# A change to a kernel

A Trainium2 kernel in raw Bass. Each change is traced through the code before it is run; then its result is given, and at the end why.

## The inputs

The reference program's inputs, by name, type and shape:

~~~text
x: float32 [1024, 512]
src: int32 [16384]
dst: int32 [16384]
L0_gnn_Wq: float32 [512, 512]
L0_gnn_bq: float32 [512]
L0_gnn_Wk: float32 [512, 512]
L0_gnn_bk: float32 [512]
L0_gnn_Wv: float32 [512, 512]
L0_gnn_bv: float32 [512]
L0_mix_W_in: float32 [512, 512]
L0_mix_b_in: float32 [512]
L0_mix_W_q: float32 [64, 4]
L0_mix_W_k: float32 [64, 4]
L0_mix_W_v: float32 [64, 64]
L0_mix_W_out: float32 [512, 512]
L0_mix_b_out: float32 [512]
L0_ffn_weight: float32 [512, 512]
L0_ffn_bias: float32 [512]
L1_gnn_Wq: float32 [2, 512, 512]
L1_gnn_bq: float32 [2, 512]
L1_gnn_Wk: float32 [2, 512, 512]
L1_gnn_Wv: float32 [2, 512, 512]
L1_gnn_Wo: float32 [2, 512, 512]
L1_gnn_bo: float32 [2, 512]
L1_gnn_W1: float32 [2, 256, 512]
L1_gnn_b1: float32 [2, 256]
L1_gnn_W2: float32 [2, 512, 256]
L1_gnn_b2: float32 [2, 512]
L1_gnn_g1: float32 [2, 512]
L1_gnn_beta1: float32 [2, 512]
L1_gnn_g2: float32 [2, 512]
L1_gnn_beta2: float32 [2, 512]
L1_gnn_ln_g: float32 [512]
L1_gnn_ln_b: float32 [512]
L1_mix_Wqkv: float32 [512, 1536]
L1_mix_Wout: float32 [512, 512]
L1_mix_bout: float32 [512]
L1_ffn_and_w1: float32 [160, 160]
L1_ffn_and_b1: float32 [160]
L1_ffn_and_w2: float32 [160, 160]
L1_ffn_and_b2: float32 [160]
L1_ffn_or_w1: float32 [160, 160]
L1_ffn_or_b1: float32 [160]
L1_ffn_or_w2: float32 [160, 160]
L1_ffn_or_b2: float32 [160]
L1_ffn_xor_w1: float32 [160, 160]
L1_ffn_xor_b1: float32 [160]
L1_ffn_xor_w2: float32 [160, 160]
L1_ffn_xor_b2: float32 [160]
~~~

## The kernel

This version passes the check below. Parts that the changes do not touch are left out, as marked.

~~~python
import numpy as np
import concourse.bass as bass
from concourse import mybir
from contextlib import ExitStack
N = 1024
D = 512
E = 16384
P = 128
TT = N // P
FC = D // P
EC = E // P
H = 8
DH = D // H
R = 4
L = 2
# ... lines 16 to 19 left out
EPS = 1e-5
NO_EDGE = -1e30
NEG = -1e6
MAGIC = 1.5 * 2.0 ** 23
GC = 2
NG = EC // GC
SHIFT = NG
RING = 8
UNITS = H * TT
LAG = 4
LAG0 = 2
# ... lines 31 to 54 left out
BETWEEN = [
    [("kxT", 0), ("v0", 0), ("xmT", 0), ("v0", 1)],
    [("kvT", 0), ("v0", 2), ("mixM", 0), ("v0", 3)],
    [("mixout", 0), ("mixout", 1), ("q0", 0)],
    [("mixout", 2), ("mixout", 3), ("q0", 1)],
    [("q0", 2)],
    [("q0", 3)],
# ... lines 62 to 67 stand in the diff
        for i in range(count):
            jobs.append(((name, i), engines[i % len(engines)]))
    A, V = "act", "dve"
    add("bounds", 1, [V])
    on_act = ("b0", "kq", "uc", "ekt", "kx", "qsT", "kxT", "kvT", "mixM")
    for job in BEFORE_COUNTS:
        jobs.append((job, A if job[0] in on_act else V))
    for t in range(TT):
        jobs.append((("counts", t), A))
        for job in BETWEEN[t]:
            jobs.append((job, A if job[0] in on_act else V))
    add("adjT", TT, [V, A])
    for n in range(TT + LAG0 + 1):
        if n == 7:
            add("wsum", 1, [V])
        if n < TT:
            jobs.append((("score0", n), V))
        if 0 <= n - LAG0 < TT:
# ... lines 86 to 96 stand in the diff
    add("den", 1, [V])
    jobs.extend([(("gv0", 0), V), (("gv0", 1), A)])
    add("zb", 4, [V])
    jobs.extend([(("gv0", 2), V), (("gv0", 3), A)])
    add("mixout1", 4, [V])
    for l in range(L):
        if l:
            add(f"gv{l}", 4, [V, A])
        for step, i in attention_order():
            engine = {"q": V, "k": V, "score": V, "turn": (V, A)[i % 2], "rsum": V, "rsum_bc": V, "agg": A}[step]
            jobs.append(((f"{step}{l}g", i), engine))
        add(f"wo{l}", FC, [V])
        add(f"h{l}", 2, [A])
        add(f"f{l}", FC, [V])
    add("gT", 4, [V])
    add("fT", 2, [V, A])
    add("hid", 2 * HG, [V, A])
    add("y", 2, [V, A])
    add("yT", 2, [V])
    return jobs
JOBS = job_table()
INDEX = {name: j for j, (name, _) in enumerate(JOBS)}
EVAC_COUNT = {}
_seen = {"act": 0, "dve": 0}
for _name, _engine in JOBS:
    _seen[_engine] += 1
    EVAC_COUNT[_name] = _seen[_engine]
COLS = {}
def _col(name, n):
    COLS[name] = (sum(w for _, w in COLS.values()), n)
for _n in ("bq", "bk", "b_in"):
    _col(_n, FC)
for _l in range(L):
# ... lines 130 to 136 left out
WSLOTS = 3
WEIGHTS = [("winT", 2), ("wqT", 0), ("wkT", 1), ("win", 0), ("wout", 1), ("ffn", 0)]
# ... lines 139 to 141 left out
WSLOT = dict(WEIGHTS)
# ... lines 143 to 147 left out
def build(nc, a, out):
# ... lines 149 to 153 left out
    with ctx:
        def sb(name, shape, dt=fp32):
            return ctx.enter_context(nc.sbuf_tensor(name, shape, dt))
        def sem(name):
            return ctx.enter_context(nc.semaphore(name))
        X = sb("X", [P, TT, D])
        xn_at = nc.sbuf_base
        XN = sb("XN", [P, TT, D])
# ... lines 162 to 174 left out
        PT = sb("PT", [P, 12288])
        KS = [KS0, nc.alloc_sbuf_tensor_at("KS1", [P, 2, N], fp32r, offset=pt_at + 4 * 10240)]
        sm_at = nc.sbuf_base
        SM = sb("SM", [P, 2, N])
# ... lines 179 to 188 left out
        mv = sb("mv", [P, TT, 2])
        rstd = sb("rstd", [P, TT])
# ... lines 191 to 193 left out
        tiny = sb("tiny", [P, 4])
# ... lines 195 to 224 left out
        def part(n, rows=P):
# ... lines 226 to 238 left out
        ek = part(256).rearrange("p (t n) -> p t n", t=TT)
        kxT = part(128).rearrange("p (c n) -> p c n", c=FC)
        xmT = part(128).rearrange("p (c n) -> p c n", c=FC)
        hm = part(128).rearrange("p (c n) -> p c n", c=FC)
        kvT = part(128).rearrange("p (c n) -> p c n", c=FC)
        kqT, kx = qz[0:97, 0:N], qz[0:32, N:N + D]
        mixM = QF[0:34, :]
        qsT = BC[:].rearrange("p a b -> p (a b)")[0:34, :]
# ... lines 247 to 252 stand in the diff
        KS1 = PT[:, 8704:8736].rearrange("p (c h) -> p c h", c=FC)
        selh = PT[:, 11392:11904].rearrange("p (c n) -> p c n", c=FC)
        blk = PT[:, 11264:11392]
        hm1 = PT[:, 11904:12032].rearrange("p (c n) -> p c n", c=FC)
        XTR, XTL = split_at("XTR", ag_at, [P, FC, N]), split_at("XTL", qs_at, [P, FC, N])
        WL = [split_at(f"WL{s}", w_at + 4 * FC * D * s, [P, FC, D]) for s in range(WSLOTS)]
        WKR = split_at("WKR", ks_at, [P, FC, D])
        ROUNDED = {"k1": WKR, "v1": WL[0], "q1": WKR, "gv0": WKR}
# ... lines 261 to 282 left out
        flags = ag[:, 576:608].rearrange("p (t j) -> p t j", t=TT)
        ysel = ag[:, 608:656].rearrange("p (t r k) -> p t r k", t=TT, r=2)
        pick = ag[:, 656:680].rearrange("p (t k) -> p t k", t=TT)
        res = ag[:, 688:704].rearrange("p (t r) -> p t r", t=TT)
        act_on = ag[:, 704:712]
        oneh = ag[:, 768:1024].rearrange("p (t r n) -> p t r n", t=TT, r=2)
        sumc = ag[:, 1024:1040].rearrange("p (c t) -> p c t", c=2)
        yk = ag[:, 2048:2096].rearrange("p (t r k) -> p t r k", t=TT, r=2)
        psum_full, dve_evacuated, act_evacuated = sem("psum_full"), sem("dve_evacuated"), sem("act_evacuated")
        w_loaded = [sem(f"w_loaded{s}") for s in range(WSLOTS)]
        row_loaded = [sem(f"row_loaded{s}") for s in range(2)]
        x_loaded = [sem(f"x_loaded{j}") for j in range(4)]
        idx_loaded, cols_loaded, bd_loaded, nib_loaded = (
            sem(n) for n in ("idx_loaded", "cols_loaded", "bd_loaded", "nib_loaded"))
        const_made, bd_cleared, blk_made, i16_made = (
            sem(n) for n in ("const_made", "bd_cleared", "blk_made", "i16_made"))
        pool_link, dve_link = sem("pool_link"), sem("dve_link")
        bounds_made, onehot_ready, onehot_used, mm_bounds = (
            sem(n) for n in ("bounds_made", "onehot_ready", "onehot_used", "minmax_made"))
        sums_made, bnd_made = sem("prefix_sums_made"), sem("bnd_made")
        v_loaded, mixrows_loaded, ones_row_made, x_var, x_std, x_shift_made = (
            sem(n) for n in ("v_loaded", "mixrows_loaded", "ones_row_made", "x_var", "x_std", "x_shift_made"))
        wq_rounded, m_rounded, m0_split, wv_rounded, wv_split, x0_rounded, keys_normed = (
            sem(n) for n in ("wq_rounded", "m_rounded", "m0_split", "wv_rounded", "wv_split", "x0_rounded", "keys_normed"))
        counts_floored, logs_taken, mask_made = sem("counts_floored"), sem("logs_taken"), sem("mask_made")
        negm_made, masked0, probs0 = sem("negm_made"), sem("masked0"), sem("probs0")
# ... lines 309 to 314 stand in the diff
            sem(n) for n in ("probs", "recips", "bn_ready", "state_ready", "act_chunk_ready"))
        q_rounded, q_split, k_rounded, sel_made = (sem(n) for n in ("q_rounded", "q_split", "k_rounded", "sel_made"))
        v0_rounded, q0_rounded, p0_rounded = (sem(n) for n in ("v0_rounded", "q0_rounded", "p0_rounded"))
        xT_rounded, w_rounded, w_split, x_whole, ffn_made, ffn_added, z_cleared = (
            sem(n) for n in ("xT_rounded", "w_rounded", "w_split", "x_whole", "ffn_made", "ffn_added", "z_cleared"))
        m1_rounded, q1_scaled_rounded, q1_scaled_split = (
            sem(n) for n in ("m1_rounded", "q1_scaled_rounded", "q1_scaled_split"))
        hid_ready, stored = sem("features_ready"), sem("stored")
        shift_added, out_summed, nibbles_added, hid_cleared, w1_split, sum_ready = (
            sem(n) for n in ("shift_added", "out_summed", "nibbles_added", "hid_cleared", "w1_split", "sum_coefficients_ready"))
        slot_of = lambda name, i: psum[:, INDEX[(name, i)] % 4, :]
        def evacuated(name, i):
            engine = JOBS[INDEX[(name, i)]][1]
            return (dve_evacuated if engine == "dve" else act_evacuated), EVAC_COUNT[(name, i)]
        def full(eng, name, i):
            eng.wait_ge(psum_full, INDEX[(name, i)] + 1)
            return slot_of(name, i)
        def done(eng, name, i):
            eng.wait_ge(*evacuated(name, i))
        def col(name, c=None):
            at, w = COLS[name]
            return cols[:, at:at + w] if c is None else cols[:, at + c:at + c + 1]
        def wtile(name):
            return W[:, WSLOT[name], :].rearrange("p (k n) -> p k n", k=FC)
        def w_ready(eng, name):
            eng.wait_ge(w_loaded[WSLOT[name]], 16 * W_ROUND[name])
# ... lines 341 to 345 left out
        def turned(eng, copy_out, l, n):
            g = n // 4
            if g >= 2:
                eng.wait_ge(psum_full, INDEX[(f"agg{l}g", g - 2)] + 1)
            else:
                eng.wait_ge(psum_full, INDEX[("mixout1", 3) if l == 0 else ("agg0g", UNITS // 4 - 1)] + 1)
# ... lines 352 to 362 left out
        def _(sp):
# ... lines 364 to 367 left out
            def load_weight(name):
                s = WSLOT[name]
                if W_BEFORE[name]:
                    sp.wait_ge(psum_full, INDEX[LAST_USE[W_BEFORE[name]]] + 1)
# ... lines 372 to 408 left out
        def _(pool):
            links = [0]
            def link(ins):
                links[0] += 1
                ins.then_inc(pool_link, 1)
                pool.wait_ge(pool_link, links[0])
# ... lines 415 to 444 left out
            for i in range(TT + 2):
# ... lines 446 to 449 left out
                if i < TT:
                    done(pool, "adjT", 6)
                    done(pool, "adjT", 7)
                    if i >= 2:
                        pool.wait_ge(masked0, i - 1)
                        pool.wait_ge(mask_made, i - 1)
# ... lines 456 to 462 stand in the diff
            def rest_of_weight(n):
                name = SPLIT_WEIGHTS[n]
                pool.wait_ge(w_rounded, n + 1)
# ... lines 466 to 472 stand in the diff
            link(nc.gpsimd.memset(blk[DH:P, DH:P], 1.0))
            link(head_mask(hm1))
            link(nc.gpsimd.memset(selh, 0.0))
            s4 = selh.rearrange("k c (e m) -> k c e m", e=2)
# ... lines 477 to 479 left out
            for j in range(4):
                done(pool, "xT2", j)
                js = slice(2 * j * P, 2 * (j + 1) * P)
# ... lines 483 to 486 left out
            for t in range(TT):
                nc.gpsimd.tensor_tensor(X[:, t, :], X[:, t, :], row("L1_mix_bout"), ALU.add).then_inc(x1_biased, 1)
# ... lines 489 to 500 left out
            for l in range(L):
                for j in range(H):
                    done(pool, f"q{l}g", j)
                    if j >= 2:
                        pool.wait_ge(psum_full, INDEX[(f"score{l}g", 8 * j - 9)] + 1)
                    pool.wait_ge(q_rounded, H * l + j + 1)
                    nc.gpsimd.tensor_tensor(QS[:, j % 2, 1, :], QF[:], QS[:, j % 2, 0, :].bitcast(fp32),
                                            ALU.subtract).then_inc(q_split, 1)
            pool.wait_ge(psum_full, INDEX[(f"turn{L - 1}g", UNITS - 1)] + 1)
# ... lines 510 to 515 left out
            for t in range(TT):
                nc.gpsimd.tensor_tensor(X[:, t, :], X[:, t, :], row("L1_gnn_ln_b"), ALU.add).then_inc(shift_added, 1)
            pool.wait_ge(shift_added, TT)
            pool.wait_ge(psum_full, INDEX[(f"wo{L - 1}", 3)] + 1)
# ... lines 520 to 524 left out
            link(nc.gpsimd.tensor_scalar(W1r[:], W1s, 1.0, None, ALU.mult))
            nc.gpsimd.tensor_tensor(W1r[64:P, :], W1s[64:P, :], W1r[64:P, :].bitcast(fp32), ALU.subtract).then_inc(w1_split, 1)
        @block.scalar
        def _(act):
            def copy_out(dst, name, i, view=None):
                src = full(act, name, i)
                src = src if view is None else view(src)
                nc.scalar.activation(dst, src, ACT.Copy).then_inc(act_evacuated, 1)
# ... lines 533 to 544 stand in the diff
                nc.scalar.activation(ROUNDED[name][:], wtile(name), ACT.Copy).then_inc(w_rounded, 1)
            act.wait_ge(bd_cleared, 1)
            for at, name in ((0, "mk"), (64, "mq")):
                for e in range(2):
                    dst = bd_flat[e * DH:(e + 1) * DH, at + R * e:at + R * e + 4 * 104].rearrange("p (c x) -> p c x", x=104)[:, :, 0:R]
                    act.dma_start(dst, a[name].unsqueeze(1).broadcast_to([DH, FC, R])).then_inc(bd_loaded, 16)
            for e in range(2):
                act.dma_start(bdv[e * DH:(e + 1) * DH, e * DH:(e + 1) * DH], a["mv"]).then_inc(bd_loaded, 16)
            src = full(act, "wqk", 0)
            nc.scalar.activation(wqkR[:, :, 0:96], src[:, 0:384].rearrange("p (c n) -> p c n", c=FC), ACT.Copy).then_inc(wq_rounded, 1)
            copy_out(bcol, "b0", 0, lambda s: s[0:97, 0:1])
            src = full(act, "wc", 0)
            nc.scalar.activation(wqkR[:, :, 96], src[:, 0:FC], ACT.Copy).then_inc(wq_rounded, 1)
            for hf in range(2):
                half = slice(hf * 4, hf * 4 + 4)
                act.wait_ge(x_var, hf + 1)
                nc.scalar.activation(rstd[:, half], rstd[:, half], ACT.Sqrt).then_inc(x_std, 1)
                act.wait_ge(x_shift_made, hf + 1)
                for t in range(hf * 4, hf * 4 + 4):
                    nc.scalar.activation(XN[:, t, :], X[:, t, :], ACT.Identity, bias=xshift[:, t:t + 1],
                                         scale=rstd[:, t:t + 1]).then_inc(rows_normed, 1)
            for j in range(2):
                src = full(act, "M", j)
                nc.scalar.activation(MR[:, 2 * j:2 * j + 2, :], src.rearrange("p (c n) -> p c n", c=2), ACT.Copy,
                                     scale=float(D) ** -0.5).then_inc(m_rounded, 1)
            act.wait_ge(v_loaded, 16)
            nc.scalar.activation(WVR[:], wv0, ACT.Copy).then_inc(wv_rounded, 1)
            for j in range(4):
                src = full(act, "xT0", j).rearrange("p (c n) -> p c n", c=FC)
                nc.scalar.activation(X0R[:, :, 2 * j * P:2 * (j + 1) * P], src, ACT.Copy).then_inc(x0_rounded, 1)
            src = full(act, "kq", 0)
            done(act, "b0", 0)
            nc.scalar.activation(kqT, src[0:97, :], ACT.Identity, bias=bcol, scale=1.0).then_inc(act_evacuated, 1)
            src = full(act, "uc", 0)
            nc.scalar.activation(ucol, src[:, 0:FC], ACT.Copy, scale=float(D) ** -0.5).then_inc(act_evacuated, 1)
            act.wait_ge(keys_max_ready, 1)
            nc.scalar.activation(kqT[0:32, :], kqT[0:32, :], ACT.Exp, bias=kmax, scale=1.0, accum_out=ksum).then_inc(keys_exp, 1)
            act.wait_ge(queries_shifted, 1)
            nc.scalar.activation(ql, ql, ACT.Exp).then_inc(queries_exp, 1)
# ... lines 584 to 586 left out
            nc.scalar.activation(kx, src[0:32, 0:D], ACT.Copy, scale=krec).then_inc(act_evacuated, 1)
            copy_out(qsT[0:32, :], "qsT", 0, lambda s: s[0:32, :])
            four32 = lambda s: s[:, 0:128].rearrange("p (c n) -> p c n", c=FC)
            for t in range(TT):
                copy_out(MASK[:, t, :], "counts", t)
                for name, i in BETWEEN[t]:
# ... lines 593 to 598 left out
                    elif name == "v0":
                        src = full(act, "v0", i).rearrange("p (t d) -> p t d", t=2)
                        nc.scalar.activation(V0R[:, 2 * i:2 * i + 2, :], src, ACT.Copy).then_inc(v0_rounded, 1)
                    elif name == "q0":
                        src = full(act, "q0", i)
                        done(act, "uc", 0)
                        nc.scalar.activation(Q0R[:, i, :], src, ACT.Identity, bias=ucol[:, i:i + 1],
                                             scale=1.0).then_inc(q0_rounded, 1)
            for i in range(1, TT, 2):
                src = full(act, "adjT", i)
                nc.scalar.activation(adj0[:, i, :], src, ACT.Sign).then_inc(act_evacuated, 1)
            for n in range(TT + LAG0 + 1):
# ... lines 611 to 613 left out
                if n >= 1 and n - 1 < TT:
                    i = n - 1
                    act.wait_ge(masked0, i + 1)
                    nc.scalar.activation(SM[:, i % 2, :], SM[:, i % 2, :], ACT.Exp, bias=nm[:, i:i + 1], scale=-1.0,
                                         accum_out=ls[:, 0, i:i + 1]).then_inc(probs0, 1)
                i = n - LAG0
                if 0 <= i < TT:
                    if i >= 1:
# ... lines 622 to 643 stand in the diff
                act.wait_ge(kneg, j + 5)
                nc.scalar.activation(SM[:, j % 2, :], SM[:, j % 2, :], ACT.Exp).then_inc(kexp, 1)
            act.wait_ge(psum_full, INDEX[("q1", 3)] + 1)
            round_weight(3)
            act.wait_ge(psum_full, INDEX[("mixM1", 1)] + 1)
            for j in range(2):
                src = slot_of("mixM1", j).rearrange("p (t d) -> p t d", t=2)
                nc.scalar.activation(M1R[:, 2 * j:2 * j + 2, :], src, ACT.Copy).then_inc(m1_rounded, 1)
            copy_out(GV[:, 2:4, :], "gv0", 1, lambda s: s.rearrange("p (t d) -> p t d", t=2))
            for j in range(FC):
                done(act, "zb", j)
                nc.scalar.activation(Q1R[:, j, :], QT1[:, j, :], ACT.Copy).then_inc(q1_scaled_rounded, 1)
            copy_out(GV[:, 6:8, :], "gv0", 3, lambda s: s.rearrange("p (t d) -> p t d", t=2))
            for l in range(L):
                for j in (1, 3) if l else ():
                    copy_out(GV[:, 2 * j:2 * j + 2, :], f"gv{l}", j, lambda s: s.rearrange("p (t d) -> p t d", t=2))
                def exp_unit(n):
                    act.wait_ge(*evacuated(f"score{l}g", n))
                    pair, e, t = unit(n)
                    if n % 16 == 0 and n >= 32:
                        act.wait_ge(recips, H // 2 * l + pair - 1)
                    nc.scalar.activation(SMs[n % SMB], SMs[n % SMB], ACT.Exp, bias=nm[:, n % 8:n % 8 + 1], scale=-1.0,
                                         accum_out=ls[:, pair % 2, 2 * t + e:2 * t + e + 1]).then_inc(probs, 1)
# ... lines 667 to 672 left out
                for step, n in attention_order():
                    if step == "q":
                        if n >= 2:
                            act.wait_ge(psum_full, INDEX[(f"score{l}g", 8 * n - 9)] + 1)
                        done(act, f"q{l}g", n)
                        nc.scalar.activation(QS[:, n % 2, 0, :], QF[:], ACT.Copy).then_inc(q_rounded, 1)
                    elif step == "k":
                        if n >= 2:
                            act.wait_ge(psum_full, INDEX[(f"score{l}g", 16 * n - 17)] + 1)
# ... lines 682 to 684 left out
                        nc.scalar.activation(KS[n % 2][:, 0, :], src, ACT.Copy).then_inc(k_rounded, 1)
                    elif step == "score" and n >= 1:
                        exp_until(n - 1)
                    elif step == "turn":
                        exp_until(n)
                        if n % 2 == 1:
                            turned(act, copy_out, l, n)
# ... lines 692 to 709 stand in the diff
                                     scale=sumc[:, 0, t:t + 1]).then_inc(out_summed, 1)
            o_v = out.rearrange("(t p) d -> p t d", p=P)
            act.wait_ge(out_summed, TT)
            act.dma_start(o_v[:, :, 112:D], X[:, :, 112:D]).then_inc(stored, 16)
            copy_out(FT[:, N:2 * N], "fT", 1)
            for i in range(1, 2 * HG, 2):
                src = full(act, "hid", i)
                nc.scalar.activation(HT[0:GU, i // 2, N:2 * N], src[0:GU, :], ACT.Relu).then_inc(act_evacuated, 1)
            copy_out(YS[:, N:2 * N], "y", 1)
            act.wait_ge(nibbles_added, 1)
            act.dma_start(o_v[:, :, 0:112], X[:, :, 0:112]).then_inc(stored, 16)
            act.wait_ge(stored, 32)
        @block.vector
        def _(dve):
            links = [0]
            def link(ins):
                links[0] += 1
# ... lines 727 to 738 stand in the diff
                links[0] += 1
            def stats_of(sources):
                sums = {}
                for t in range(TT + 1):
                    if t < TT:
                        nc.vector.bn_stats(st[:, t, :], sources(t)).then_inc(dve_link, 1)
                        links[0] += 1
                        sums[t] = links[0]
                    if t >= 1:
# ... lines 748 to 770 stand in the diff
            link(nc.vector.tensor_copy(drow_f, idx_i[:, 2 * P:3 * P]))
            nc.vector.tensor_reduce(cmin, drow_f, AX.X, ALU.min)
            link(nc.vector.tensor_reduce(cmax, drow_f, AX.X, ALU.max))
            nc.vector.tensor_copy(cm8[:, 0:8], cmin.broadcast_to([P, 8]))
            nc.vector.tensor_copy(cm8[:, 8:16], cmax.broadcast_to([P, 8])).then_inc(mm_bounds, 1)
            src = full(dve, "bounds", 0)
            nc.vector.tensor_reduce(glow, src[0:8, 0:P].rearrange("p (g c) -> p g c", c=GC), AX.X, ALU.min)
            nc.vector.tensor_reduce(ghigh, src[0:8, P:2 * P].rearrange("p (g c) -> p g c", c=GC), AX.X, ALU.max).then_inc(dve_evacuated, 1)
# ... lines 779 to 789 left out
            nc.vector.tensor_scalar(bnd[:, 2:3], src[0:8, 0:1], float(SHIFT), None, ALU.add).then_inc(dve_evacuated, 1)
# ... lines 791 to 795 left out
            def x_scale(hf):
# ... lines 797 to 799 left out
                nc.vector.scalar_tensor_tensor(xshift[:, half], mv[:, half, 0], -1.0, rstd[:, half],
                                               ALU.mult, ALU.mult).then_inc(x_shift_made, 1)
            for hf in range(2):
# ... lines 803 to 807 left out
                nc.vector.tensor_scalar(rstd[:, half], mv[:, half, 1], EPS, None, ALU.add).then_inc(x_var, 1)
# ... lines 809 to 824 left out
            for j in range(4):
                js = slice(2 * j * P, 2 * (j + 1) * P)
# ... lines 827 to 869 left out
            for t in range(TT):
                first = dve.value_load(bnd_i[t:t + 1, 0:1], min_val=0, max_val=NG - 1)
                end = dve.value_load(bnd_i[t:t + 1, 1:2], min_val=1, max_val=NG)
                before = dve.value_load(bnd_i[t:t + 1, 2:3], min_val=0, max_val=SHIFT + TT * NG)
                with dve.Fori(first, end) as g:
                    at = (g + before) % (RING // GC) * GC
# ... lines 876 to 883 left out
            for i in range(0, TT, 2):
                src = full(dve, "adjT", i)
                nc.vector.tensor_scalar(adj0[:, i, :], src, 1.0, None, ALU.min).then_inc(dve_evacuated, 1)
            for n in range(TT + LAG0 + 1):
                if n == 6:
# ... lines 889 to 891 left out
                    nc.vector.tensor_reduce(tiny[:, 1:2], wfl, AX.X, ALU.add, apply_absolute_value=True).then_inc(wstat, 1)
                if n == 7:
                    src = full(dve, "wsum", 0)
                    nc.vector.tensor_scalar(tiny[:, 2:3], src[:, 0:1], -1.0 / (D * D), None, ALU.mult).then_inc(wmean, 1)
                    nc.vector.tensor_scalar(tiny[:, 3:4], src[:, 1:2], 1.0 / (D * D), None, ALU.mult).then_inc(dve_evacuated, 1)
                if n < TT:
                    src = full(dve, "score0", n)
                    if n >= 2:
                        dve.wait_ge(psum_full, INDEX[("turn0", n - 2)] + 1)
                    else:
                        dve.wait_ge(*evacuated("adjT", 7))
                    nc.vector.scalar_tensor_tensor(SM[:, n % 2, :], src, crow[:, n:n + 1], adj0[:, n, :],
                                                   ALU.add, ALU.mult).then_inc(dve_evacuated, 1)
                    dve.wait_ge(*evacuated("score0", n))
                    dve.wait_ge(negm_made, n + 1)
                    nc.vector.tensor_tensor_reduce(out=SM[:, n % 2, :], in0=SM[:, n % 2, :], in1=negm[:, n % 2, :],
                                                   scale=-1.0, scalar=3e38, op0=ALU.add, op1=ALU.min,
                                                   accum_out=nm[:, n:n + 1]).then_inc(masked0, 1)
                i = n - LAG0
                if 0 <= i < TT:
                    src = full(dve, "turn0", i)
                    dve.wait_ge(p0_rounded, i + 1)
# ... lines 914 to 919 stand in the diff
                    src = full(dve, "attn0", i)
                    nc.vector.scalar_tensor_tensor(X[:, i, :], src[:, 0:D], rl[:, i:i + 1], X[:, i, :],
# ... lines 922 to 936 stand in the diff
                    dve.wait_ge(*evacuated("wsum", 0))
                if j >= 2:
                    dve.wait_ge(ffn_added, j - 1)
                nc.vector.scalar_tensor_tensor(y, src, tiny[:, 3:4], fb, ALU.mult, ALU.add).then_inc(dve_evacuated, 1)
                dve.wait_ge(*evacuated("ffn", j))
# ... lines 942 to 959 stand in the diff
            nc.vector.tensor_tensor(kvT1, src[:, 0:D].rearrange("p (c n) -> p c n", c=FC), blk4, ALU.mult)
            hm8 = hm1.rearrange("p c (h r) -> p c h r", r=R)[:, :, :, 0]
            nc.vector.tensor_tensor(KS1, src[:, D:D + 32].rearrange("p (c h) -> p c h", c=FC), hm8, ALU.mult).then_inc(dve_evacuated, 1)
            for j in range(4):
                if j == 0:
                    dve.wait_ge(psum_full, INDEX[("kv1", 0)] + 1)
                elu1(QT1[:, j, :], "q1", j, 4 + j)
            for j in range(2):
                src = two(full(dve, "mixM1", j))
                dve.wait_ge(m1_rounded, j + 1)
                nc.vector.tensor_tensor(M1L[:, 2 * j:2 * j + 2, :], src, M1R[:, 2 * j:2 * j + 2, :].bitcast(fp32),
                                        ALU.subtract).then_inc(dve_evacuated, 1)
# ... lines 972 to 974 left out
            nc.vector.reciprocal(zT[0:8, :], zT[0:8, :]).then_inc(dve_evacuated, 1)
            copy_out(GV[:, 0:2, :], "gv0", 0, two)
            for j in range(4):
                src = full(dve, "zb", j)
                nc.vector.tensor_tensor(QT1[:, j, :], QT1[:, j, :], src, ALU.mult).then_inc(dve_evacuated, 1)
            for j in range(4):
                dve.wait_ge(q1_scaled_rounded, j + 1)
                nc.vector.tensor_tensor(Q1L[:, j, :], QT1[:, j, :], Q1R[:, j, :].bitcast(fp32), ALU.subtract).then_inc(q1_scaled_split, 1)
            copy_out(GV[:, 4:6, :], "gv0", 2, two)
            dve.wait_ge(x1_biased, TT)
            for j in range(4):
                src = two(full(dve, "mixout1", j))
                nc.vector.tensor_tensor(X[:, 2 * j:2 * j + 2, :], src, X[:, 2 * j:2 * j + 2, :], ALU.add).then_inc(dve_evacuated, 1)
            def branch_and_norm(name, bias, g, be):
                for c in range(FC):
                    src = full(dve, name, c)
                    nc.vector.scalar_tensor_tensor(XT[:, c, :], src, col(bias, c), XT[:, c, :],
                                                   ALU.add, ALU.add).then_inc(dve_evacuated, 1)
# ... lines 993 to 999 left out
            def batchnorm(g, be, c0, c1):
                std(c1, c0)
                scale, shift = bns[:, c0:c1], bns[:, FC + c0:FC + c1]
# ... lines 1003 to 1012 left out
            for l in range(L):
# ... lines 1014 to 1016 left out
                for step, n in attention_order():
# ... lines 1018 to 1029 left out
                    elif step == "score":
# ... lines 1031 to 1035 left out
                        nc.vector.tensor_tensor_reduce(out=SMs[n % SMB], in0=src, in1=MASK[:, unit(n)[2], :],
                                                       scale=-1.0, scalar=-0.1 * NO_EDGE, op0=ALU.add, op1=ALU.min,
# ... lines 1038 to 1073 left out
            for n in range(TT + 3):
                t = n
                if t < TT:
# ... lines 1077 to 1079 left out
                    ins = nc.vector.scalar_tensor_tensor(SM[:, t % 2, 0:D], src, mv[:, t, 0:1], row("L1_gnn_ln_g"),
# ... lines 1081 to 1167 left out
        def _(pe):
            waited = {}
            def wait(s, v):
                if waited.get(id(s), 0) < v:
                    pe.wait_ge(s, v)
                    waited[id(s)] = v
            def begin(name, i):
                j = INDEX[(name, i)]
                if j >= 4:
                    wait(*evacuated(*JOBS[j - 4][0]))
                return slot_of(name, i)
# ... lines 1179 to 1183 left out
            def end(ins):
                ins.then_inc(psum_full, 1)
# ... lines 1186 to 1215 left out
            def split_token_major(name, wr, wl, jobs=range(4)):
                xt = "xT1" if name == "ffn" else "xT2"
                for j in jobs:
                    slot = begin(name, j)
                    need(xt, j)
                    for hf in range(2):
                        ts = slice((2 * j + hf) * P, (2 * j + hf + 1) * P)
                        dst = slot[:, hf * D:(hf + 1) * D]
                        if wl is None:
                            for k in range(FC):
                                mm(dst, XTR[:, k, ts], wr[:, k, :], k == 0, False)
                                last = mm(dst, XTL[:, k, ts], wr[:, k, :], False, k == FC - 1)
                        else:
                            last = parts(dst, lambda k: (XTR[:, k, ts], XTL[:, k, ts]), lambda k: (wr[:, k, :], wl[:, k, :]), FC)
                    end(last)
            def split_weight(name):
                wait(w_split, SPLIT_WEIGHTS.index(name) + 1)
                return ROUNDED[name], WL[WSLOT[name]]
# ... lines 1234 to 1248 stand in the diff
            mm(slot[0:8, 0:P], cm8[:, 0:8], ident[:], True, True)
            end(mm(slot[0:8, P:2 * P], cm8[:, 8:16], ident[:], True, True))
            def mixer_step(name, i):
                slot = begin(name, i)
                if name == "before":
# ... lines 1254 to 1286 left out
                elif name == "xT0":
                    pe.wait_ge(rows_normed, 2 * i + 2)
                    for c in range(FC):
                        for t in (2 * i, 2 * i + 1):
                            at = (2 * c + t % 2) * P
# ... lines 1292 to 1360 left out
            for t in range(TT):
                slot = begin("counts", t)
                first = pe.value_load(bnd_i[t:t + 1, 0:1], min_val=0, max_val=NG - 1)
# ... lines 1364 to 1367 left out
                with pe.Fori(first, end_) as g:
                    at = (g + before) % (RING // GC) * GC
# ... lines 1370 to 1387 left out
            for n in range(TT + LAG0 + 1):
# ... lines 1389 to 1401 left out
                if 0 <= i < TT:
                    slot = begin("turn0", i)
                    pe.wait_ge(probs0, i + 1)
                    for s in range(TT):
                        last = turn(slot[:, s * P:(s + 1) * P], SM[:, i % 2, s * P:(s + 1) * P])
                    end(last)
                i = n - LAG0 - 1
                if i >= 0:
                    slot = begin("attn0", i)
# ... lines 1411 to 1422 stand in the diff
            slot = begin("kv1", 0)
            for c in range(FC):
                cs = slice(c * P, (c + 1) * P)
                for t in range(TT):
                    mm(slot[:, cs], V1[:, t, cs], K1[:, t, cs], t == 0, t == TT - 1)
# ... lines 1428 to 1456 left out
            wait(q1_scaled_split, 4)
# ... lines 1458 to 1476 left out
            def both_heads(l, n):
                pair, _, t = unit(n)
# ... lines 1479 to 1499 left out
            for l in range(L):
# ... lines 1501 to 1505 left out
                for step, n in attention_order():
                    slot = begin(f"{step}{l}g", n)
                    if step == "q":
                        pair, hf = n // 2, n % 2
# ... lines 1510 to 1571 left out
            for i in range(2 * HG):
                slot = begin("hid", i)
                need("fT", i % 2)
                for hf in range(2):
                    at = i % 2 * N + hf * D
                    last = mm(slot[0:GU, hf * D:(hf + 1) * D], W1r[:, i // 2 * GU:(i // 2 + 1) * GU], FT[:, at:at + D], True, True)
                end(last)
            for j in range(2):
# ... lines 1580 to 1582 left out
                for hf in range(2):
                    at = j * N + hf * D
# ... lines 1585 to 1599 left out
    src, dst = g["src"].reshape(EC, P), g["dst"].reshape(EC, P)
# ... lines 1601 to 1638 left out
~~~

## The check

Each version is built for the chip and then run in the instruction-level simulator with its race detector on. The run must end, and the outputs must be finite and agree with the reference within bounds. A version can fail by a data race, a semaphore race, a deadlock, NaN or inf, wrong values, a read of memory that it has not written, or a refusal by the build. The simulator fills memory that was never written with NaN and refuses most reads of bytes that still belong to an earlier tile. The race detector takes semaphore waits and drains, with what follows from them, as order. Queue order serves between TensorE's matmuls and transposes, except in the row-tile case below; on another engine it does not order a compute instruction's write after an earlier compute instruction's read, whatever the distance. It also counts as data races, when nothing orders them, two engines on one PSUM bank and 32-partition quadrant, reads included; two matmuls from different row tiles of one tiling mode into one bank and quadrant; and two Pool instructions in which different Q7 cores both read or both write the same 16 partitions, the cores being counted from each operand's start partition. A wait on an engine's compute instruction covers its earlier compute instructions. Most reads of SBUF or PSUM bytes last written under another tensor's name are refused, padding included.

## Change 1, to the kernel above

~~~diff
--- before.py
+++ after.py
@@ -62,6 +62,9 @@
     [],
     [],
 ]
+AFTER_ATTN0 = [("xT1", 1), ("xT1", 2), ("ffn", 0), ("xT1", 3), ("ffn", 1), ("ffn", 2), ("ffn", 3),
+               ("xT2", 0), ("k1", 0), ("xT2", 1), ("v1", 0), ("k1", 1), ("xT2", 2), ("v1", 1), ("k1", 2),
+               ("xT2", 3), ("v1", 2), ("k1", 3), ("v1", 3)]
 def job_table():
     jobs = []
     def add(name, count, engines):
@@ -86,11 +89,10 @@
             jobs.append((("turn0", n - LAG0), V))
         if n - LAG0 >= 1:
             jobs.append((("attn0", n - LAG0 - 1), V))
-    add("xT1", FC, [V])
-    add("ffn", 4, [V])
-    add("xT2", FC, [V])
-    add("k1", 4, [V])
-    add("v1", 4, [A])
+        if n == TT + LAG0 - 1:
+            jobs.append((("xT1", 0), V))
+    for job in AFTER_ATTN0:
+        jobs.append((job, A if job[0] == "v1" else V))
     add("kv1", 1, [V])
     add("q1", 4, [V])
     add("mixM1", 2, [V])
@@ -247,6 +249,7 @@
         bcol, kmax, ksum, krec = tiny[0:97, 0:1], tiny[0:32, 1:2], tiny[0:32, 2:3], tiny[0:32, 3:4]
         ucol, crow = rl[:, 8:12], bns[:]
         xshift = nm[:]
+        XN1 = PT[:, 4096:8192].rearrange("p (t d) -> p t d", t=TT)
         K1 = PT[:, 0:4096].rearrange("p (t d) -> p t d", t=TT)
         V1 = PT[:, 4096:8192].rearrange("p (t d) -> p t d", t=TT)
         kvT1 = PT[:, 8192:8704].rearrange("p (c n) -> p c n", c=FC)
@@ -309,6 +312,7 @@
         rows_normed, var_ready, std_ready = sem("rows_normed"), sem("var_ready"), sem("std_ready")
         keys_max_ready, keys_exp, queries_shifted, queries_exp, queries_normed = (
             sem(n) for n in ("keys_max_ready", "keys_exp", "queries_shifted", "queries_exp", "queries_normed"))
+        x2_var, x2_std, x2_shift_made = (sem(n) for n in ("x2_var", "x2_std", "x2_shift_made"))
         wstat, wsign, wmean, ffn_row = sem("w_sums"), sem("w_signs"), sem("w_mean"), sem("ffn_row_used")
         kneg, kexp, x1_biased = sem("min_ready"), sem("elu_exp"), sem("x1_biased")
         probs, recips, bn_ready, state_ready, act_chunk_ready = (
@@ -456,7 +460,7 @@
                     nc.gpsimd.tensor_scalar(negm[:, i % 2, :], adj0[:, i, :], -NEG, NEG, ALU.mult, ALU.add).then_inc(negm_made, 1)
                     nc.gpsimd.tensor_scalar(KR[:, i % 2, :], MASK[:, i, :], 1.0, None, ALU.max).then_inc(counts_floored, 1)
                     link(nc.gpsimd.tensor_scalar(MASK[:, i, :], MASK[:, i, :], 0.5, NO_EDGE, ALU.is_lt, ALU.mult))
-            for j in range(4):
+            def add_ffn(j):
                 xs = X[:, 2 * j:2 * j + 2, :]
                 pool.wait_ge(ffn_made, j + 1)
                 nc.gpsimd.tensor_tensor(xs, xs, SM[:, j % 2, :].rearrange("p (t d) -> p t d", t=2), ALU.add).then_inc(ffn_added, 1)
@@ -466,7 +470,11 @@
                 nc.gpsimd.tensor_tensor(WL[WSLOT[name]][:], wtile(name), ROUNDED[name][:].bitcast(fp32),
                                         ALU.subtract).then_inc(w_split, 1)
             rest_of_weight(0)
+            add_ffn(0)
+            add_ffn(1)
+            add_ffn(2)
             rest_of_weight(1)
+            add_ffn(3)
             pool.wait_ge(rows_normed, 3 * TT)
             link(nc.gpsimd.memset(blk, 0.0))
             link(nc.gpsimd.memset(blk[0:DH, 0:DH], 1.0))
@@ -533,12 +541,11 @@
             def take_std(n, c0=0, c1=TT):
                 act.wait_ge(var_ready, n)
                 nc.scalar.activation(rstd[:, c0:c1], rstd[:, c0:c1], ACT.Sqrt).then_inc(std_ready, 1)
-            def round_xT(n):
-                for j in range(4):
-                    src = full(act, f"xT{n}", j).rearrange("p (c n) -> p c n", c=FC)
-                    if n == 2:
-                        act.wait_ge(psum_full, INDEX[("ffn", j)] + 1)
-                    nc.scalar.activation(XTR[:, :, 2 * j * P:2 * (j + 1) * P], src, ACT.Copy).then_inc(xT_rounded, 1)
+            def round_xT(n, j):
+                src = full(act, f"xT{n}", j).rearrange("p (c n) -> p c n", c=FC)
+                if n == 2:
+                    act.wait_ge(psum_full, INDEX[("ffn", j)] + 1)
+                nc.scalar.activation(XTR[:, :, 2 * j * P:2 * (j + 1) * P], src, ACT.Copy).then_inc(xT_rounded, 1)
             def round_weight(n):
                 name = SPLIT_WEIGHTS[n]
                 w_ready(act, name)
@@ -622,22 +629,42 @@
                         act.wait_ge(psum_full, INDEX[("attn0", i - 1)] + 1)
                     src = full(act, "turn0", i)
                     nc.scalar.activation(P0R[:].rearrange("p s n -> p (s n)"), src, ACT.Copy).then_inc(p0_rounded, 1)
-            act.wait_ge(wmean, 1)
-            wf = wtile("ffn")
-            nc.scalar.activation(WL[WSLOT["ffn"]][:], wf, ACT.Sign, bias=tiny[:, 2:3], scale=1.0).then_inc(wsign, 1)
-            take_std(1)
-            round_xT(1)
+                if n == TT:
+                    act.wait_ge(wmean, 1)
+                    wf = wtile("ffn")
+                    nc.scalar.activation(WL[WSLOT["ffn"]][:], wf, ACT.Sign, bias=tiny[:, 2:3], scale=1.0).then_inc(wsign, 1)
+                    take_std(1, 0, 6)
+            round_xT(1, 0)
+            round_xT(1, 1)
+            round_xT(1, 2)
+            take_std(2, 6, TT)
             act.wait_ge(mask_made, TT)
             round_weight(0)
+            round_xT(1, 3)
+            def normalise_pair(j):
+                pair = slice(2 * j, 2 * j + 2)
+                act.wait_ge(x2_var, j + 1)
+                nc.scalar.activation(rstd[:, pair], rstd[:, pair], ACT.Sqrt).then_inc(x2_std, 1)
+                act.wait_ge(x2_shift_made, j + 1)
+                for t in (2 * j, 2 * j + 1):
+                    nc.scalar.activation(XN[:, t, :], X[:, t, :], ACT.Identity, bias=xshift[:, t:t + 1],
+                                         scale=rstd[:, t:t + 1]).then_inc(rows_normed, 1)
+            def elu_exp(j):
+                act.wait_ge(kneg, j + 1)
+                nc.scalar.activation(SM[:, j % 2, :], SM[:, j % 2, :], ACT.Exp).then_inc(kexp, 1)
+            def copy_v1(j):
+                copy_out(V1[:, 2 * j:2 * j + 2, :], "v1", j, lambda s: s.rearrange("p (t d) -> p t d", t=2))
+            normalise_pair(0)
+            round_xT(2, 0)
             act.wait_ge(psum_full, INDEX[("ffn", 3)] + 1)
             round_weight(1)
-            take_std(2)
-            round_xT(2)
-            for j in range(4):
-                act.wait_ge(kneg, j + 1)
-                nc.scalar.activation(SM[:, j % 2, :], SM[:, j % 2, :], ACT.Exp).then_inc(kexp, 1)
-            for j in range(4):
-                copy_out(V1[:, 2 * j:2 * j + 2, :], "v1", j, lambda s: s.rearrange("p (t d) -> p t d", t=2))
+            for j in range(1, 4):
+                normalise_pair(j)
+                round_xT(2, j)
+                elu_exp(j - 1)
+                copy_v1(j - 1)
+            elu_exp(3)
+            copy_v1(3)
             act.wait_ge(psum_full, INDEX[("k1", 3)] + 1)
             round_weight(2)
             for j in range(4):
@@ -692,18 +719,18 @@
                     elif step == "agg":
                         copy_out(AG[:, n // 4, n % 4 * 256:(n % 4 + 1) * 256], f"agg{l}g", n, lambda s: s[:, 0:256])
                 def bn_third_chunk(n):
-                    take_std(2 * n + 3, 0, FC - 1)
+                    take_std(2 * n + 7, 0, FC - 1)
                     act.wait_ge(bn_ready, 2 * n + 1)
                     nc.scalar.activation(XT[:, 2, :], XT[:, 2, :], ACT.Identity, bias=bns[:, 6:7],
                                          scale=bns[:, 2:3]).then_inc(act_chunk_ready, 1)
-                    take_std(2 * n + 4, FC - 1, FC)
+                    take_std(2 * n + 8, FC - 1, FC)
                 bn_third_chunk(2 * l)
                 for c in range(2):
                     src = full(act, f"h{l}", c)
                     nc.scalar.activation(KR[:, c, :], src, ACT.Relu, bias=col(f"gb1{l}", c), scale=1.0).then_inc(act_evacuated, 1)
                 bn_third_chunk(2 * l + 1)
-            take_std(3 + 4 * L)
-            take_std(4 + 4 * L)
+            take_std(7 + 4 * L)
+            take_std(8 + 4 * L)
             act.wait_ge(sum_ready, 1)
             for t in range(TT):
                 nc.scalar.activation(X[:, t, :], X[:, t, :], ACT.Identity, bias=sumc[:, 1, t:t + 1],
@@ -727,12 +754,15 @@
                 ins.then_inc(dve_link, 1)
                 dve.wait_ge(dve_link, links[0])
             rounds = [0]
+            def var(n_cols, first=0):
+                rounds[0] += 1
+                nc.vector.tensor_scalar(rstd[:, first:n_cols], mv[:, first:n_cols, 1], EPS, None, ALU.add).then_inc(var_ready, 1)
+            def inverse(n_cols, first=0):
+                dve.wait_ge(std_ready, rounds[0])
+                link(nc.vector.reciprocal(rstd[:, first:n_cols], rstd[:, first:n_cols]))
             def std(n_cols, first=0):
-                rounds[0] += 1
-                part = rstd[:, first:n_cols]
-                nc.vector.tensor_scalar(part, mv[:, first:n_cols, 1], EPS, None, ALU.add).then_inc(var_ready, 1)
-                dve.wait_ge(std_ready, rounds[0])
-                link(nc.vector.reciprocal(part, part))
+                var(n_cols, first)
+                inverse(n_cols, first)
             def row_stats(t, src):
                 link(nc.vector.bn_stats(st[:, t, :], src))
                 nc.vector.bn_aggr(mv[:, t, :], st[:, t, :]).then_inc(dve_link, 1)
@@ -748,23 +778,20 @@
                         dve.wait_ge(dve_link, sums[t - 1])
                         nc.vector.bn_aggr(mv[:, t - 1, :], st[:, t - 1, :]).then_inc(dve_link, 1)
                         links[0] += 1
-            def normalise():
-                dve.wait_ge(dve_link, links[0])
-                std(TT)
-                for t in range(TT):
-                    nc.vector.tensor_scalar(XN[:, t, :], X[:, t, :], mv[:, t, 0:1], rstd[:, t:t + 1],
+            def normalise(*tiles):
+                for t in tiles:
+                    nc.vector.tensor_scalar(XN1[:, t, :], X[:, t, :], mv[:, t, 0:1], rstd[:, t:t + 1],
                                             ALU.subtract, ALU.mult).then_inc(rows_normed, 1)
             def copy_out(dst, name, i, view=None):
                 src = full(dve, name, i)
                 src = src if view is None else view(src)
                 nc.vector.tensor_copy(dst, src).then_inc(dve_evacuated, 1)
             two = lambda s: s.rearrange("p (t d) -> p t d", t=2)
-            def rest_of_xT(n):
-                for j in range(4):
-                    js = slice(2 * j * P, 2 * (j + 1) * P)
-                    src = full(dve, f"xT{n}", j).rearrange("p (c n) -> p c n", c=FC)
-                    dve.wait_ge(xT_rounded, 4 * (n - 1) + j + 1)
-                    nc.vector.tensor_tensor(XTL[:, :, js], src, XTR[:, :, js].bitcast(fp32), ALU.subtract).then_inc(dve_evacuated, 1)
+            def rest_of_xT(n, j):
+                js = slice(2 * j * P, 2 * (j + 1) * P)
+                src = full(dve, f"xT{n}", j).rearrange("p (c n) -> p c n", c=FC)
+                dve.wait_ge(xT_rounded, 4 * (n - 1) + j + 1)
+                nc.vector.tensor_tensor(XTL[:, :, js], src, XTR[:, :, js].bitcast(fp32), ALU.subtract).then_inc(dve_evacuated, 1)
             dve.wait_ge(idx_loaded, 16)
             nc.vector.tensor_copy(dst_f, idx_i[:, 0:P])
             nc.vector.tensor_copy(src_f, idx_i[:, P:2 * P])
@@ -914,6 +941,9 @@
                     nc.vector.tensor_tensor(P0L[:].rearrange("p s n -> p (s n)"), src,
                                             P0R[:].rearrange("p s n -> p (s n)").bitcast(fp32), ALU.subtract).then_inc(dve_evacuated, 1)
                 i = n - LAG0 - 1
+                if i == 6:
+                    inverse(6)
+                    normalise(0, 1, 2, 3)
                 if i >= 0:
                     dve.wait_ge(probs0, i + 1)
                     link(nc.vector.reciprocal(rl[:, i:i + 1], ls[:, 0, i:i + 1]))
@@ -922,15 +952,32 @@
                                                    ALU.mult, ALU.add).then_inc(dve_evacuated, 1)
                     dve.wait_ge(*evacuated("attn0", i))
                     row_stats(i, X[:, i, :])
-            normalise()
-            rest_of_xT(1)
+                    dve.wait_ge(dve_link, links[0])
+                    if i == 5:
+                        var(6)
+                    if i == 6:
+                        normalise(4, 5)
+                        rest_of_xT(1, 0)
+            var(TT, 6)
+            rest_of_xT(1, 1)
+            inverse(TT, 6)
+            normalise(6, 7)
+            rest_of_xT(1, 2)
+            rest_of_xT(1, 3)
             row_ready(dve, "L0_ffn_bias")
             fb = row("L0_ffn_bias").unsqueeze(1).broadcast_to([P, 2, D])
             def ffn_stats(j):
+                pair = slice(2 * j, 2 * j + 2)
                 dve.wait_ge(ffn_added, j + 1)
                 for t in (2 * j, 2 * j + 1):
                     row_stats(t, X[:, t, :])
-            for j in range(4):
+                dve.wait_ge(dve_link, links[0])
+                nc.vector.tensor_scalar(rstd[:, pair], mv[:, pair, 1], EPS, None, ALU.add).then_inc(x2_var, 1)
+                dve.wait_ge(x2_std, j + 1)
+                link(nc.vector.reciprocal(rstd[:, pair], rstd[:, pair]))
+                nc.vector.scalar_tensor_tensor(xshift[:, pair], mv[:, pair, 0], -1.0, rstd[:, pair],
+                                               ALU.mult, ALU.mult).then_inc(x2_shift_made, 1)
+            def ffn_out(j):
                 y = two(SM[:, j % 2, :])
                 src = two(full(dve, "ffn", j))
                 if j == 0:
@@ -942,18 +989,29 @@
                 link(nc.vector.tensor_scalar(y, y, -1.0, 1.0, ALU.max, ALU.min))
                 link(nc.vector.tensor_scalar(y, y, 7.0, MAGIC, ALU.mult, ALU.add))
                 nc.vector.tensor_scalar(y, y, MAGIC, 1.0 / 7.0, ALU.subtract, ALU.mult).then_inc(ffn_made, 1)
-                if j >= 1:
-                    ffn_stats(j - 1)
-            ffn_stats(3)
-            normalise()
-            rest_of_xT(2)
             def elu1(dst, name, j, n):
                 src = full(dve, name, j)
                 nc.vector.tensor_scalar(SM[:, n % 2, :], src, 0.0, None, ALU.min).then_inc(kneg, 1)
                 dve.wait_ge(kexp, n + 1)
                 nc.vector.scalar_tensor_tensor(dst, src, 0.0, SM[:, n % 2, :], ALU.max, ALU.add).then_inc(dve_evacuated, 1)
-            for j in range(4):
+            def elu_k1(j):
                 elu1(K1[:, 2 * j:2 * j + 2, :].rearrange("p t d -> p (t d)"), "k1", j, j)
+            ffn_out(0)
+            ffn_out(1)
+            ffn_stats(0)
+            ffn_out(2)
+            rest_of_xT(2, 0)
+            ffn_stats(1)
+            ffn_out(3)
+            ffn_stats(2)
+            rest_of_xT(2, 1)
+            ffn_stats(3)
+            elu_k1(0)
+            rest_of_xT(2, 2)
+            elu_k1(1)
+            rest_of_xT(2, 3)
+            elu_k1(2)
+            elu_k1(3)
             dve.wait_ge(blk_made, 1)
             src = full(dve, "kv1", 0)
             blk4 = blk.unsqueeze(1).broadcast_to([P, FC, P])
@@ -1234,15 +1292,14 @@
             def turn(slot_part, src):
                 rows, n = src.shape[0], src.shape[1]
                 return nc.tensor.transpose(slot_part, src, ident[0:rows, 0:rows])
-            def xT(n):
-                for j in range(4):
-                    slot = begin(f"xT{n}", j)
-                    pe.wait_ge(rows_normed, TT * n + 2 * j + 2)
-                    for c in range(FC):
-                        for t in (2 * j, 2 * j + 1):
-                            at = (2 * c + t % 2) * P
-                            last = turn(slot[:, at:at + P], XN[:, t, c * P:(c + 1) * P])
-                    end(last)
+            def xT(n, j):
+                slot = begin(f"xT{n}", j)
+                pe.wait_ge(rows_normed, TT * n + 2 * j + 2)
+                for c in range(FC):
+                    for t in (2 * j, 2 * j + 1):
+                        at = (2 * c + t % 2) * P
+                        last = turn(slot[:, at:at + P], (XN1 if n == 1 else XN)[:, t, c * P:(c + 1) * P])
+                end(last)
             pe.wait_ge(const_made, 1)
             pe.wait_ge(mm_bounds, 1)
             slot = begin("bounds", 0)
@@ -1411,12 +1468,16 @@
                     need("v0", *range(4))
                     need("turn0", i)
                     end(parts(slot[:, 0:D], lambda s: (P0R[:, s, :], P0L[:, s, :]), lambda s: (V0R[:, s, :], V0L[:, s, :]), TT))
-            xT(1)
-            pe.wait_ge(wsign, 1)
-            split_token_major("ffn", WL[WSLOT["ffn"]], None)
-            xT(2)
-            for name in ("k1", "v1"):
-                split_token_major(name, *split_weight(name))
+                if i == TT - 2:
+                    xT(1, 0)
+            for name, j in AFTER_ATTN0:
+                if name in ("xT1", "xT2"):
+                    xT(int(name[-1]), j)
+                elif name == "ffn":
+                    wait(wsign, 1)
+                    split_token_major("ffn", WL[WSLOT["ffn"]], None, jobs=(j,))
+                else:
+                    split_token_major(name, *split_weight(name), jobs=(j,))
             pe.wait_ge(blk_made, 1)
             need("k1", 3)
             need("v1", 3)
~~~

### Trace

1. The diff, in order.
 - `AFTER_ATTN0` and `job_table`: the xT1, ffn, xT2, k1 and v1 jobs interleave, and xT1 0 goes before attn0 7. PSUM slots and `EVAC_COUNT` change.
 - `XN1`: a new view of PT[:, 4096:8192], the columns of `V1`.
 - Semaphores `x2_var`, `x2_std`, `x2_shift_made` are added.
 - Pool: `add_ffn(j)`, with `rest_of_weight(1)` between calls 2 and 3.
 - ACT: `round_xT(n, j)`, split `take_std`, `normalise_pair`, and an interleaved loop of `elu_exp` and `copy_v1`. Later `take_std` arguments grow by 4.
 - DVE: `std` split into `var` and `inverse`, `normalise(*tiles)` into XN1, per-pair `rest_of_xT`, `ffn_stats` with a handshake, and a new order.
 - PE: per-job `xT`, reading XN1 when n is 1, and a loop over `AFTER_ATTN0`.

2. Do the jobs match the engines' order around attn0? In the table at n = 9 the order is turn0 7, attn0 6, xT1 0; at n = 10 it is attn0 7. PE calls `xT(1, 0)` under `if i == TT - 2`, so after attn0 6. DVE evacuates turn0 7, attn0 6, then `rest_of_xT(1, 0)`, then attn0 7. The three agree, so the counts stay true.

3. Does the first normalisation get its scale? `var(6)` at i = 5 (n = 8) makes rounds 1 and var_ready 1. ACT's `take_std(1, 0, 6)` stands at its n = 8, after it rounded turn0 6, which DVE needs before attn0 5. So std_ready reaches 1, and DVE's `inverse(6)` at i = 6 passes. `var(TT, 6)` makes 2, answered by `take_std(2, 6, TT)` after ACT's `round_xT(1, 2)`. ACT needs xT1 1 and xT1 2 first. xT1 2 waits rows_normed at 8 + 6 = 14, met by tiles 0 to 5, which were normalised before `inverse(TT, 6)`. No cycle there.

4. rows_normed: ACT adds 8 for layer 0, DVE adds 8 into XN1, and ACT adds 8 for xT2. ACT's third set follows x2_var 1, which DVE raises after its own 8. The waits 8+2j+2 and 16+2j+2 therefore each mean particular tiles.

5. XN1 shares bytes with V1. ACT writes V1 in `copy_v1(0)` after `full(act, "v1", 0)`. By then PE has completed xT1 3, an earlier job in psum_full, so the transposes have read XN1. Whether anything earlier still lives in PT[:, 4096:8192] while attn0 6 and 7 run depends on left-out lines; the printed lines do not settle it.

6. Pool: `add_ffn(0..2)` waits ffn_made 1, 2, 3; then `rest_of_weight(1)` waits w_rounded 2. ACT's `round_weight(1)` waits psum_full of ffn 3, preceded by `normalise_pair(0)` and `round_xT(2, 0)`. `normalise_pair(0)` needs x2_var 1 from DVE's `ffn_stats(0)`, which needs ffn_added 1, met. xT2 0 needs rows_normed 18, met by that pair. Pool then reaches `add_ffn(3)`. This part moves.

7. Now DVE against ACT through the middle. DVE runs: `ffn_out(0)`, `ffn_out(1)`, `ffn_stats(0)`, `ffn_out(2)`, `rest_of_xT(2, 0)`, `ffn_stats(1)`, `ffn_out(3)`, `ffn_stats(2)`, `rest_of_xT(2, 1)`, `ffn_stats(3)`, `elu_k1(0)`. ACT runs for j = 1: `normalise_pair(1)`, `round_xT(2, 1)`, `elu_exp(0)`, `copy_v1(0)`; then j = 2 opens with `normalise_pair(2)`.
 - `ffn_stats(1)`: x2_var becomes 2, ACT takes the root, x2_std becomes 2, DVE raises x2_shift_made 2. ACT normalises tiles 2 and 3, and xT2 1 is rounded.
 - `elu_exp(0)` on ACT: `act.wait_ge(kneg, j + 1)` with j = 0 needs kneg 1.
 - Who raises kneg? `elu1` does, in `nc.vector.tensor_scalar(SM[:, n % 2, :], src, 0.0, None, ALU.min).then_inc(kneg, 1)`. The first call is `elu_k1(0)`, after `ffn_stats(3)`.
 - DVE at `ffn_stats(2)`: x2_var becomes 3, then `dve.wait_ge(x2_std, j + 1)` needs 3. The third increment of x2_std is in `normalise_pair(2)`, behind `elu_exp(0)` on ACT.
 So ACT waits for kneg 1 behind DVE's `ffn_stats(2)`, and DVE waits for x2_std 3 behind ACT's `elu_exp(0)`. Is there another source? x2_std is a new semaphore and its only increment is in `normalise_pair`; kneg's printed increment is in `elu1`, and the passing code waits kneg 1 for k1's own first minimum. Each queue carries out its waits in program order: the Trainium skill's PSUM page calls the ScalarE and VectorE queues strict FIFO. No timing breaks this circle.

8. A second count, at the later `take_std` calls. Before, two `normalise()` calls made rounds 1 and 2, and the layers began at `take_std(3)`. Now `var` is called twice and x2_var is separate, so the first batchnorm `std` makes var_ready 3 and waits std_ready 3. ACT's `take_std(2 * n + 7, ...)` waits var_ready 7 at n = 0. Unless hidden lines add to var_ready, that would be another circle, met much later.

9. SM reuse: `ffn_out(2)` waits ffn_added 1 before rewriting SM[:, 0], and `elu_k1(0)` follows ffn_added 4 in `ffn_stats(3)`. No overwrite in flight. The rstd pairs and xshift of each `ffn_stats` are disjoint columns, with ACT's square root ordered by x2_var and x2_std. Operands are SBUF fp32 tiles, legal for both engines.

10. Weighing: the circle of step 7 is certain on every schedule and is met before batchnorm. The count in step 8 points the same way. A collision in PT is only possible, from unseen lines. The forecast is that the run stops with ACT at kneg 1 and DVE at x2_std 3: a deadlock.

Verdict before the run: it deadlocks (chance of passing: 3 in 100).

### Result

The version failed with a data race.

~~~text
RaceCondition: Single-core race (core 0)
READ(SM) without proper synchronization with prior op WRITE(SM) which is DVE instruction #445, but this READ is only synchronized with DVE instructions through #444.
Prior Instruction I-2575 : DVE TensorScalarPtr wait:S[dve_evacuated]>=45 out=[dt.float32@SM_set:[[2048, 128], [1, 1024]]] in=[dt.float32@slots_set+1024:[[4096, 128], [1, 1024]], dt.float32@tiny_set+3:[[4, 128], [1, 1]], dt.float32@BC_set:[[1024, 128], [0, 2], [1, 512]]] op0=AluOpType.mult reverse0=False op1=AluOpType.add reverse1=False apply_transpose=False is_tensor_scalar_addr=False is_scalar_tensor_tensor=True is_tensor_tensor_scan=False negate_second_output=False  update:S[dve_evacuated]++1
Current Instruction I-2577 : DVE TensorScalarPtr wait:S[dve_evacuated]>=57 out=[dt.float32@SM_set:[[2048, 128], [1, 1024]]] in=[dt.float32@SM_set:[[2048, 128], [1, 1024]], -1, 1] op0=AluOpType.max reverse0=False op1=AluOpType.min reverse1=False apply_transpose=False is_tensor_scalar_addr=False is_scalar_tensor_tensor=False is_tensor_tensor_scan=False negate_second_output=False  update:S[dve_link]++1
~~~

## Trying a fix

I-2575 is ffn 0's scalar_tensor_tensor into SM, DVE #445; I-2577 is its first clamp. The clamp's wait, dve_evacuated 57, reaches only #444. AFTER_ATTN0 counts ffn 0 before xT1 3, but DVE runs the change's rest_of_xT(1, 3) before ffn_out(0): xT1 3 makes 57 and ffn 0 makes 58. The same slip puts xT2 0 before ffn 3, and xT2 1, 2 and 3 each before the k1 job that the table puts first. This repair puts DVE in table order; PE already follows that table, so DVE moves. Step 7's circle needs normalise_pair(2) before elu_exp(0), and ffn_stats(3) after elu_k1(0) but before elu_k1(1), which reuses SM[:, 1]. Step 8's counts must return to 3 and 4: var_ready still gets only two earlier increments.

~~~diff
--- before.py
+++ after.py
@@ -659,7 +659,9 @@
             act.wait_ge(psum_full, INDEX[("ffn", 3)] + 1)
             round_weight(1)
+            normalise_pair(1)
             for j in range(1, 4):
-                normalise_pair(j)
                 round_xT(2, j)
+                if j < 3:
+                    normalise_pair(j + 1)
                 elu_exp(j - 1)
                 copy_v1(j - 1)
@@ -720,9 +722,9 @@
                         copy_out(AG[:, n // 4, n % 4 * 256:(n % 4 + 1) * 256], f"agg{l}g", n, lambda s: s[:, 0:256])
                 def bn_third_chunk(n):
-                    take_std(2 * n + 7, 0, FC - 1)
+                    take_std(2 * n + 3, 0, FC - 1)
                     act.wait_ge(bn_ready, 2 * n + 1)
                     nc.scalar.activation(XT[:, 2, :], XT[:, 2, :], ACT.Identity, bias=bns[:, 6:7],
                                          scale=bns[:, 2:3]).then_inc(act_chunk_ready, 1)
-                    take_std(2 * n + 8, FC - 1, FC)
+                    take_std(2 * n + 4, FC - 1, FC)
                 bn_third_chunk(2 * l)
                 for c in range(2):
@@ -730,6 +732,6 @@
                     nc.scalar.activation(KR[:, c, :], src, ACT.Relu, bias=col(f"gb1{l}", c), scale=1.0).then_inc(act_evacuated, 1)
                 bn_third_chunk(2 * l + 1)
-            take_std(7 + 4 * L)
-            take_std(8 + 4 * L)
+            take_std(3 + 4 * L)
+            take_std(4 + 4 * L)
             act.wait_ge(sum_ready, 1)
             for t in range(TT):
@@ -964,5 +966,4 @@
             normalise(6, 7)
             rest_of_xT(1, 2)
-            rest_of_xT(1, 3)
             row_ready(dve, "L0_ffn_bias")
             fb = row("L0_ffn_bias").unsqueeze(1).broadcast_to([P, 2, D])
@@ -998,18 +999,19 @@
                 elu1(K1[:, 2 * j:2 * j + 2, :].rearrange("p t d -> p (t d)"), "k1", j, j)
             ffn_out(0)
+            rest_of_xT(1, 3)
             ffn_out(1)
             ffn_stats(0)
             ffn_out(2)
-            rest_of_xT(2, 0)
             ffn_stats(1)
             ffn_out(3)
+            rest_of_xT(2, 0)
             ffn_stats(2)
+            elu_k1(0)
             rest_of_xT(2, 1)
             ffn_stats(3)
-            elu_k1(0)
+            elu_k1(1)
             rest_of_xT(2, 2)
-            elu_k1(1)
+            elu_k1(2)
             rest_of_xT(2, 3)
-            elu_k1(2)
             elu_k1(3)
             dve.wait_ge(blk_made, 1)
~~~

Every DVE evacuation from ffn 0 to k1 3 now has its table ordinal, so the clamp waits for 58. Followed job by job, ACT reaches x2_std 3 before needing kneg 1, and x2_std 4 before needing kneg 2; Pool's fourth addition comes before SM[:, 1] is reused. Batchnorm continues at var_ready 3. The remaining risk is an overlap in left-out buffers or weight loads that the early stop hid; a pass is more likely than not. Chance of passing: 82 in 100.

The patched version passed the check.

The run confirms the version as patched, simulator only, not on a chip; no hunk was tested alone. It cures the fault, but xT1 3 and xT2 0 now follow `ffn_out(0)` and `ffn_out(3)` on DVE. "the clamp waits for 58" is false: it waits for 57, now ffn 0's own increment. "needs" is too strong: `ffn_stats(3)` may precede `elu_k1(0)` if `normalise_pair(3)` precedes `elu_exp(0)`.

## Why change 1 failed

`EVAC_COUNT` numbers each job by its place among its engine's jobs in the table, and `dve.wait_ge(*evacuated("ffn", j))` trusts that number. The base kernel had all four xT1 jobs before ffn in both orders.

The Trainium skill's VectorE page says that a DRAIN does not make a same-engine read after write safe. It measured stale tails and `[P,1]` scalars, not a whole tile read from its first element, so harm from this pair on a chip is unclear (not run).

The trace in hindsight. Step 2 went wrong. It checked only the jobs around attn0 and closed with "The three agree, so the counts stay true", assuming that for the rest of `AFTER_ATTN0`. Setting the printed list beside DVE's printed calls, one by one, shows the swaps.

On SM, step 9 asked only about overwriting and never tested the wait between the write and the next read.

The circle of step 7 follows from the printed code, and so does the wrong count of step 8: `var` is called twice, so the first batchnorm makes 3, not 7. Both lie later in DVE's order than I-2577, so the race comes first; no run shows either. Step 10 named a certain fault without asking what precedes it. The patched version has neither: `normalise_pair(2)` stands before `elu_exp(0)` and `normalise_pair(3)` before `elu_exp(1)`, with `ffn_stats(3)` between `elu_k1(0)` and `elu_k1(1)`, and `take_std` starts at `2 * n + 3` again.

To carry over. Where semaphore values are numbered from a job table, and a change interleaves that table, compare the table's order for each engine with the order in which that engine's code makes the increments, over the whole changed stretch.
